# A change to a kernel

A Trainium2 kernel in raw Bass. Each change is traced through the code before it is run; then its result is given, and at the end why.

## The inputs

The reference program's inputs, by name, type and shape:

~~~text
L0_attn_x: float32 [16, 512, 256]
L0_attn_norm_w: float32 [256]
L0_attn_norm_b: float32 [256]
L0_attn_in_proj_w: float32 [1288, 256]
L0_attn_conv_w: float32 [768, 4]
L0_attn_conv_b: float32 [768]
L0_attn_dt_bias: float32 [8]
L0_attn_A_log: float32 [8]
L0_attn_D: float32 [8]
L0_attn_rms_w: float32 [512]
L0_attn_out_proj_w: float32 [256, 512]
L0_ffn_tile_sigs: float32 [8, 256]
L0_ffn_W: float32 [8, 256, 256]
L0_ffn_b: float32 [8, 256]
~~~

## The kernel

This version passes the check below. Parts that the changes do not touch are left out, as marked.

~~~python
import concourse.bass as bass
from concourse import mybir
from contextlib import ExitStack
import numpy as np
P = 128
SEQS, SEQ, DM = 16, 512, 256
TOK = SEQS * SEQ
NCH = TOK // P
CPS = SEQ // P
KT = DM // P
H, HD, NST = 8, 64, 128
DI = H * HD
ZT = DI // P
XT = (DI + 2 * NST) // P
DPROJ = 2 * DI + 2 * NST + H
TAPS = 4
# ... lines 17 to 20 left out
PARTS = 3
def program(nc, x, norm_w, norm_b, in_proj_w, conv_w, conv_b, dt_bias, A_log, D, rms_w, out_proj_w,
# ... lines 23 to 31 left out
    ctx = ExitStack()
    with ctx:
        def sem(name):
            return ctx.enter_context(nc.semaphore(name))
        def sbuf(stack, name, shape, dt=fp32):
            return stack.enter_context(nc.sbuf_tensor(name, shape, dt))
        bankL = ctx.enter_context(nc.psum_tensor("bankL", [P, 2 * 512], fp32))
        bank = [ctx.enter_context(nc.psum_tensor(f"bank{i}", [P, 512], fp32)) for i in range(6)]
        ident = sbuf(ctx, "ident", [P, P])
        ident_b = sbuf(ctx, "ident_b", [P, P], bf16)
        wz = sbuf(ctx, "w_in", [P, 2, KT, DPROJ], fp16)
        wo = sbuf(ctx, "w_out", [P, ZT, DM])
# ... lines 44 to 46 left out
        cw = sbuf(ctx, "cw", [P, XT, TAPS])
        cb = sbuf(ctx, "cb", [P, XT])
        D_bc = sbuf(ctx, "D_bc", [P, H])
        blk = sbuf(ctx, "blk", [PARTS * H, H, P], bf16)
        maskneg = sbuf(ctx, "maskneg", [P, P], bf16)
        norm_st = sbuf(ctx, "norm_st", [P, NCH, 2])
        dt_all = sbuf(ctx, "dt_all", [P, NCH, H])
        w_all = sbuf(ctx, "w_all", [P, NCH, H])
        ea_all = sbuf(ctx, "ea_all", [P, NCH, H])
        tot_all = sbuf(ctx, "tot_all", [P, NCH, H])
        pos_all = sbuf(ctx, "pos_all", [P, NCH], i32)
        epsc = sbuf(ctx, "epsc", [P, 1])
        mhalf = sbuf(ctx, "mhalf", [P, 8])
# ... lines 60 to 93 left out
        xg = sbuf(p1_stack, "xg", [P, 4, CPS, DM])
        x1g = sbuf(p1_stack, "x1g", [P, 2, CPS, DM])
        xTs = sbuf(p1_stack, "xTs", [P, 2, 2, KT, SEQ], fp16)
# ... lines 97 to 102 left out
        t = [sbuf(p2_stack, f"t{i}", [P, NCH * H]) for i in range(6)]
        csp = sbuf(p2_stack, "csp", [P, NCH, PARTS * H], bf16)
        csT = sbuf(p2_stack, "csT", [PARTS * H, TOK // 2], bf16)
        ohb = sbuf(p2_stack, "ohb", [P, NCH * E], bf16)
        keep = sbuf(p2_stack, "keep", [P, E, NCH])
        sm = sbuf(p2_stack, "sm", [P, 6, NCH])
        smi = sbuf(p2_stack, "smi", [P, E], i32)
        sx = sbuf(p2_stack, "sx", [P, 2, CPS, DM])
        idx = sbuf(p2_stack, "idx", [P, 2, CPS], i32)
        p2_stack.close()
        pre_stack.close()
        ffn_stack.close()
        xT = sbuf(ctx, "xT", [P, 2, 2, KT, SEQ], fp16)
        vraw = sbuf(ctx, "vraw", [P, XT, TAPS - 1 + SEQ])
        xc = sbuf(ctx, "xc", [P, 2, XT, SEQ])
        sz = sbuf(ctx, "sz", [P, 2, CPS, DI])
# ... lines 119 to 125 stand in the diff
        Sd = sbuf(ctx, "Sd", [P, DI])
        yo = sbuf(ctx, "yo", [P, DI])
        y = sbuf(ctx, "y", [P, 2, DI])
        ysq = sbuf(ctx, "ysq", [P, DI])
        ssq = sbuf(ctx, "ssq", [P, CPS])
        ms = sbuf(ctx, "ms", [P, CPS])
        rstd = sbuf(ctx, "rstd", [P, CPS])
        yT = sbuf(ctx, "yT", [P, ZT, P])
        xin = sbuf(ctx, "xin", [P, 2, CPS, DM])
        gin = sbuf(ctx, "gin", [P, 2, CPS, DM])
        gidx = sbuf(ctx, "gidx", [P, 2, CPS], i32)
        xn = sbuf(ctx, "xn", [P, CPS, DM])
        fo = sbuf(ctx, "fo", [P, 2, DM])
        ob = sbuf(ctx, "ob", [P, CPS, DM])
        csl = sbuf(ctx, "csl", [32, 2, SEQ], bf16)
        csr = sbuf(ctx, "csr", [32, 2, H, CPS, P], bf16)
        w_loaded, small_loaded, fw_loaded = sem("w_loaded"), sem("small_loaded"), [sem("fw_loaded0"), sem("fw_loaded1")]
        fb_loaded = sem("fb_loaded")
        const_ready, pstep = sem("const_ready"), sem("pool_setup_step")
        wtr_done, wtr_evac = sem("wtr_done"), sem("wtr_evac")
        wlink, bias_mm, nb_ready = sem("setup_vector_step"), sem("bias_mm"), sem("nb_ready")
        setup_done, zero_written, z_ready = sem("setup_done"), sem("zero_written"), sem("zeros_ready")
        x_loaded = [sem(f"x_loaded{r}") for r in range(4)]
        aggr_go, scatter_go, gather_go = sem("aggr_go"), sem("scatter_go"), sem("gather_go")
        stats, aggr, var_ready, rs_ready, x1_ready, xn_ready = (
            sem(n) for n in ("stats_done", "aggr_done", "var_ready", "rs_ready", "x1_ready", "xn_ready"))
        T_done, hi_ready, lo_ready, sc_done, sd_ready = (sem(n) for n in ("T_done", "hi_ready", "lo_ready", "sc_done", "sd_ready"))
        xT_stored = [sem(f"xT_stored{r}") for r in range(2)]
        vstep, softexp_in, softexp_out, a_ready, cs_mm, cs_copied, exps_done = (sem(n) for n in (
            "vstep", "softexp_in", "softexp_out", "a_ready", "cs_mm", "cs_copied", "exps_done"))
        csp_ready, csT_done, csT_evac, cs_stored = (sem(n) for n in ("csp_ready", "csT_done", "csT_evac", "cs_stored"))
        oh_ready, rank_mm, pos_ready = (sem(n) for n in ("oh_ready", "rank_mm", "pos_ready"))
        sx_ready, idx_ready = sem("sx_ready"), sem("idx_ready")
        scattered = [sem(f"scattered{r}") for r in range(2)]
        ft_loaded = [sem(f"ft_loaded{r}") for r in range(4)]
        fT_done, fhi, flo, fmm, fsilu = (sem(n) for n in ("fT_done", "ffn_hi", "ffn_lo", "ffn_mm", "ffn_silu"))
        g_stored = [sem(f"g_stored{r}") for r in range(4)]
        main_const = sem("main_const")
        xT_loaded = [sem(f"xT_loaded{b}") for b in range(2)]
        cs_loaded = [sem(f"cs_loaded{b}") for b in range(2)]
        xin_loaded = [sem(f"xin_loaded{b}") for b in range(2)]
        g_loaded = [sem(f"g_loaded{b}") for b in range(2)]
        inproj_done, inproj_evac, tap0, conv_step, xc_ready, sz_ready = (sem(n) for n in (
            "inproj_done", "inproj_evac", "tap0_ready", "conv_step", "xc_ready", "sz_ready"))
        xsT_done, xsT_evac, L_done, exp_done, B_done, B_evac, G_done = (sem(n) for n in (
            "xsT_done", "xsT_evac", "L_done", "exp_done", "B_done", "B_evac", "G_done"))
        yoff_done, yd_done, snew_done, yT_done, yT_evac, o_done = (sem(n) for n in (
# ... lines 173 to 180 stand in the diff
        N_SMALL = 16 * 11
        block = ctx.enter_context(nc.Block())
        @block.sync
        def _(sp):
            sp.dma_start(wrow[:, 0:10, :], in_proj_w[0:10 * P, :].rearrange("(m p) d -> p m d", p=P)).then_inc(w_loaded, 16)
            sp.dma_start(wrow[0:H, 10, :], in_proj_w[10 * P:DPROJ, :]).then_inc(w_loaded, 16)
            sp.dma_start(worow[:, :, :], out_proj_w.rearrange("(m p) c -> p m c", p=P)).then_inc(w_loaded, 16)
            sp.dma_start(sig[0:E, :], tile_sigs).then_inc(w_loaded, 16)
            with nc.allow_non_contiguous_dma(reason="small vectors by channel"):
# ... lines 190 to 192 left out
                sp.dma_start(cw[:, :, :], conv_w.rearrange("(m p) t -> p m t", p=P)).then_inc(small_loaded, 16)
# ... lines 194 to 196 left out
                sp.dma_start(D_bc[:, :], D.partition_broadcast(P)).then_inc(small_loaded, 16)
# ... lines 198 to 220 left out
            for half in range(2):
                sp.wait_ge(csT_evac, 4 * (half + 1))
                sp.dma_start(cs_d[:, half * TOK // 2:(half + 1) * TOK // 2], csT[:, :]).then_inc(cs_stored, 16)
                sp.wait_ge(cs_stored, 16 * (half + 1))
            for b in range(2):
                sp.wait_ge(scattered[b], 16 * CPS * SEQS // 2)
# ... lines 227 to 241 left out
            for b in range(2):
                sp.wait_ge(xT_stored[b], 16 * (SEQS // 2 + 1))
# ... lines 244 to 246 left out
            def load_rest(s, b):
                sp.dma_start(xin[:, b, :, :], x_g[s]).then_inc(xin_loaded[b], 16)
                src = cs_d.rearrange("r (s t) -> s r t", t=SEQ)[s]
                sp.dma_start(csl[0:PARTS * H, b, :], src).then_inc(cs_loaded[b], 16)
                sp.dma_start(csr[PARTS * H:PARTS * (H + 1), b, :, :, :].rearrange("o h c l -> o h (c l)"),
                             src.rearrange("(o h) t -> o h t", h=H)).then_inc(cs_loaded[b], 16)
# ... lines 253 to 255 left out
            def main_io(s, b, first, last):
                if not last:
                    if not first:
                        sp.wait_ge(fin_step, 12 * s)
# ... lines 260 to 263 left out
                if not first:
                    sp.wait_ge(fin_step, 12 * s)
# ... lines 266 to 273 left out
            sp.wait_ge(fin_step, 12 * SEQS)
            sp.dma_start(out_g[SEQS - 1], ob[:, :, :]).then_inc(out_stored, 16)
            sp.wait_ge(out_stored, 16 * SEQS)
        @block.gpsimd
        def _(pool):
# ... lines 279 to 314 left out
            pool.tensor_copy(ident_b[:, :], ident[:, :]).then_inc(const_ready, 1)
            def roots(q):
                for r in range(4):
                    pool.wait_ge(var_ready, 4 * q + r + 1)
                    pool.tensor_tensor(rs2[:, :, :], var2[:, :, :], mhalf[:, :].rearrange("p (c k) -> p c k", k=2), ALU.pow).then_inc(rs_ready, 1)
            with pool.Fori(0, 4) as q:
                roots(q)
            pool.wait_ge(sd_ready, SEQS)
            for b in range(2):
                pool.wait_ge(xT_stored[b], 16 * (SEQS // 2 + 1))
# ... lines 325 to 327 left out
            def scatter(q):
                for r in range(2):
# ... lines 330 to 332 left out
                    pool.sem_inc(scatter_go, 1)
                    for c in range(CPS):
                        pool.indirect_dma_start(out=sorted_d, out_offset=bass.IndirectOffsetOnAxis(ap=idx[:, r, c:c + 1], axis=0),
                                                in_=sx[:, r, c, :], in_offset=None).then_inc(scattered[r], 16)
            with pool.Fori(0, SEQS // 2) as q:
                scatter(q)
            for r in range(4):
                pool.wait_ge(g_stored[r], 16 * (FT // 4))
# ... lines 341 to 386 stand in the diff
            for k in range(KT):
                for m, (c0, cn) in enumerate(wcols):
                    act.wait_ge(wtr_done, n + 1)
                    act.activation(wT[:, k, c0:c0 + cn], bank[n % 2][:, 0:cn], ACT.Copy).then_inc(wtr_evac, 1)
                    n += 1
            act.wait_ge(small_loaded, 16 * 8)
            for kc in range(ZT):
                act.wait_ge(wtr_done, n + 1)
                act.activation(wo[:, kc, :], bank[n % 2][:, 0:DM], ACT.Identity, scale=rmsw[:, kc:kc + 1]).then_inc(wtr_evac, 1)
                n += 1
            act.wait_ge(wtr_done, n + 1)
            act.activation(neg[:, :, :], bank[n % 2][:, 0:KT * E].rearrange("p (k e) -> p k e", e=E), ACT.Copy).then_inc(wtr_evac, 1)
            act.activation(a_bc[:, :], a_bc[:, :], ACT.Exp).then_inc(setup_done, 1)
            def highs(q):
                for r in range(4):
# ... lines 402 to 404 left out
                    for k in range(KT):
                        act.activation(xTs[:, r % 2, 0, k, :], bank[2 * (r % 2) + k][:, :], ACT.Copy).then_inc(hi_ready, 1)
            act.sem_inc(xT_stored[0], 16)
            act.sem_inc(xT_stored[1], 16)
            with act.Fori(0, 4) as q:
                highs(q)
            act.wait_ge(softexp_in, 1)
            act.activation(t[1][:, :], t[1][:, :], ACT.Exp).then_inc(softexp_out, 1)
            act.wait_ge(cs_copied, 1)
            act.activation(ea_all[:, :, :].rearrange("p c h -> p (c h)"), t[2][:, :], ACT.Exp).then_inc(exps_done, 1)
            act.activation(tot_all[:, :, :].rearrange("p c h -> p (c h)"), bank[1][:, :], ACT.Exp).then_inc(exps_done, 1)
            act.activation(w_all[:, :, :].rearrange("p c h -> p (c h)"), bank[2][:, :], ACT.Exp).then_inc(exps_done, 1)
            for g in range(8):
# ... lines 418 to 420 left out
                act.activation(csT[:, (g % 4) * 1024:(g % 4 + 1) * 1024],
                               bank[3 + g % 2][0:PARTS * H, :].bitcast(bf16), ACT.Copy).then_inc(csT_evac, 1)
            def rows(q, first):
                for r in range(2):
                    if not first:
                        act.wait_ge(scattered[r], 16 * CPS * q)
                    act.activation(sx[:, r, :, :].rearrange("p c d -> p (c d)"),
                                   xn_all[:, bass.ts(2 * q + r, CPS), :].rearrange("p c d -> p (c d)"), ACT.Copy).then_inc(sx_ready, 1)
            rows(0, True)
            with act.Fori(1, SEQS // 2) as q:
                rows(q, False)
            def split_hi(n, r):
                act.wait_ge(fT_done, n + 1)
                act.activation(fxT[:, r % 2, 0, :, :], bank[r % 2][:, 0:DM].rearrange("p (k t) -> p k t", k=KT), ACT.Copy).then_inc(fhi, 1)
            def experts(q, more, first):
                for r in range(4):
                    n = 4 * q + r
                    if more or r < 3:
                        split_hi(n + 1, (r + 1) % 4)
                    act.wait_ge(fmm, n + 1)
                    if not first:
                        act.wait_ge(g_stored[r], 16 * q)
                    act.activation(gt[:, r, :], bank[2 + r % 2][:, 0:DM], ACT.Silu, scale=1.0 / WS).then_inc(fsilu, 1)
            split_hi(0, 0)
            experts(0, True, True)
            with act.Fori(1, FT // 4 - 1) as q:
                experts(q, True, False)
            experts(FT // 4 - 1, False, False)
            act.wait_ge(main_const, 3)
            for r in range(4):
                act.wait_ge(g_stored[r], 16 * (FT // 4))
# ... lines 452 to 458 stand in the diff
                    act.activation(xc[:, b, u, :], vraw[:, u, TAPS - 1:], ACT.Identity, bias=cb[:, u:u + 1],
# ... lines 460 to 507 stand in the diff
            def wl(ins):
                steps[0] += 1
                ins.then_inc(wlink, 1)
                dve.wait_ge(wlink, steps[0])
            for k in range(KT):
                dve.wait_ge(fw_loaded[k], 16)
                wl(nc.vector.tensor_scalar(fw[:, 0, k, :, :], fstage[:, :, :], WS, None, ALU.mult))
                wl(nc.vector.scalar_tensor_tensor(fw[:, 1, k, :, :].rearrange("p e d -> p (e d)"), fstage[:, :, :].rearrange("p e d -> p (e d)"),
                                                  WS, fw[:, 0, k, :, :].rearrange("p e d -> p (e d)"), ALU.mult, ALU.subtract))
# ... lines 517 to 519 left out
            wl(nc.vector.tensor_scalar(f2(fb[0:64, :, :]), f2(fstage[0:64, :, :]), WS, None, ALU.mult))
            wl(nc.vector.scalar_tensor_tensor(f2(fb[32:64, :, :]), f2(fstage[32:64, :, :]), WS, f2(fb[32:64, :, :]), ALU.mult, ALU.subtract))
            dve.wait_ge(small_loaded, 16 * 8)
            for k in range(KT):
                last = nc.vector.tensor_scalar(nbrep[:, k, :], ones[:, :], nwb[:, 1, k:k + 1], WS, ALU.mult, ALU.mult)
            last.then_inc(nb_ready, 1)
            wl(nc.vector.tensor_scalar(nw64[:, :], nwb[:, 0, :], WS, None, ALU.mult))
            dve.wait_ge(wtr_evac, 2 * NW)
            for k in range(KT):
                wl(nc.vector.tensor_scalar(wz[:, 0, k, :], wT[:, k, :], nw64[:, k:k + 1], None, ALU.mult))
                wl(nc.vector.scalar_tensor_tensor(wz[:, 1, k, :], wT[:, k, :], nw64[:, k:k + 1], wz[:, 0, k, :], ALU.mult, ALU.subtract))
            dve.wait_ge(wtr_evac, 2 * NW + ZT + 1)
# ... lines 532 to 542 left out
            nc.vector.tensor_scalar(a_bc[:, :], a_bc[:, :], -1.0, None, ALU.mult).then_inc(setup_done, 1)
            def norm(q):
                for r in range(4):
# ... lines 546 to 551 left out
                    dve.sem_inc(aggr_go, 1)
# ... lines 553 to 557 left out
                    nc.vector.tensor_scalar(var2[:, :, 1:2], mv[:, :, 1:2], 1.0 + EPS, EPS * EPS, ALU.mult, ALU.add).then_inc(var_ready, 1)
# ... lines 559 to 583 left out
            dve.wait_ge(sd_ready, SEQS)
            for b in range(2):
                dve.wait_ge(xT_stored[b], 16 * (SEQS // 2 + 1))
            link(nc.vector.tensor_scalar(c3(t[0][:, :]), sd_all[:, :, H:2 * H], 1.0 / WS, None, ALU.mult))
            link(nc.vector.tensor_tensor(c3(t[0][:, :]), c3(t[0][:, :]), bc(dtb[:, :]), ALU.add))
            nc.vector.scalar_tensor_tensor(t[1][:, :], t[0][:, :], -1.0, t[0][:, :], ALU.mult, ALU.min).then_inc(softexp_in, 1)
# ... lines 590 to 600 left out
            nc.vector.tensor_tensor(c3(t[0][:, :]), dt_all[:, :, :], bc(a_bc[:, :]), ALU.mult).then_inc(a_ready, 1)
# ... lines 602 to 605 left out
            part = lambda k: csp[:, :, k * H:(k + 1) * H]
# ... lines 607 to 611 left out
            nc.vector.tensor_tensor(part(2), c3(t[3][:, :]), c3(t[4][:, :]), ALU.subtract).then_inc(csp_ready, 1)
# ... lines 613 to 640 left out
            for half in range(2):
                f0 = half * (FT // 2)
                link(nc.vector.tensor_tensor(tv, t[5][:, f0:f0 + FT // 2].unsqueeze(2).to_broadcast([P, FT // 2, E]),
                                             sm[:, 3, 0:E].unsqueeze(1).to_broadcast([P, FT // 2, E]), ALU.is_ge))
                link(nc.vector.tensor_reduce(t[4][:, f0:f0 + FT // 2], tv, AX.X, ALU.add))
            link(nc.vector.tensor_scalar(t[4][:, 0:FT], t[4][:, 0:FT], float(E - 1), None, ALU.min))
            nc.vector.tensor_copy(te[:, :], t[4][:, 0:FT]).then_inc(pos_ready, 1)
            def slots(q, first):
                for r in range(2):
                    if not first:
                        dve.wait_ge(scattered[r], 16 * CPS * q)
                    nc.vector.tensor_copy(idx[:, r, :], pos_all[:, bass.ts(2 * q + r, CPS)]).then_inc(idx_ready, 1)
            slots(0, True)
            with dve.Fori(1, SEQS // 2) as q:
                slots(q, False)
            def lows(q):
                for r in range(4):
                    n = 4 * q + r
                    dve.wait_ge(fhi, n + 1)
                    nc.vector.tensor_tensor(fxT[:, r % 2, 1, :, :], bank[r % 2][:, 0:DM].rearrange("p (k t) -> p k t", k=KT),
                                            fxT[:, r % 2, 0, :, :], ALU.subtract).then_inc(flo, 1)
            with dve.Fori(0, FT // 4) as q:
                lows(q)
            for r in range(4):
                dve.wait_ge(g_stored[r], 16 * (FT // 4))
            dve.wait_ge(cs_stored, 32)
# ... lines 667 to 743 stand in the diff
            mm, tr = nc.tensor.matmul, nc.tensor.transpose
            pe.wait_ge(const_ready, 1)
            pe.wait_ge(w_loaded, 64)
            n = 0
            for k in range(KT):
                for m, (c0, cn) in enumerate(wcols):
                    if n >= 2:
                        pe.wait_ge(wtr_evac, n - 1)
                    tr(bank[n % 2][:, 0:cn], wrow[0:cn, m, k * P:(k + 1) * P], ident[0:cn, 0:cn]).then_inc(wtr_done, 1)
                    n += 1
            for kc in range(ZT):
                pe.wait_ge(wtr_evac, n - 1)
                for m in range(KT):
                    last = tr(bank[n % 2][:, m * P:(m + 1) * P], worow[:, m, kc * P:(kc + 1) * P], ident[:, :])
# ... lines 758 to 760 left out
            for k in range(KT):
                last = tr(bank[n % 2][:, k * E:(k + 1) * E], sig[0:E, k * P:(k + 1) * P], ident[0:E, 0:E])
# ... lines 763 to 765 left out
            for k in range(KT):
                mm(bank[2][:, :], nbrep[:, k, :], wT[:, k, 0:DI], start=(k == 0), stop=(k == KT - 1))
# ... lines 768 to 804 left out
            mm(bank[1][:, :], ones_b[:, :], ohb[:, :], start=True, stop=True).then_inc(rank_mm, 1)
# ... lines 806 to 833 left out
            with pe.Fori(1, FT // 4 - 1) as q:
# ... lines 835 to 837 left out
            def in_proj(s, b, u, first):
                if u == 0:
                    pe.wait_ge(xT_loaded[b], 8 * (s - b) + 16)
                if not (first and u < 2):
                    pe.wait_ge(inproj_evac, 10 * s + u - 1)
                o = bank[u % 2][:, :]
                i = 0
                if u >= XT:
                    mm(o, pick[:, :], zbias[:, :], start=True, stop=False)
                for k in range(KT):
                    for a, w in ((0, 0), (1, 0), (0, 1)):
                        i += 1
                        if u < XT:
                            last = mm(o, wz[:, w, k, DI + u * P:DI + (u + 1) * P], xT[:, b, a, k, :], start=(i == 1), stop=(i == 3 * KT))
                        else:
                            c = u - XT
                            last = mm(o, xT[:, b, a, k, c * P:(c + 1) * P], wz[:, w, k, 0:DI], start=False, stop=(i == 3 * KT))
                last.then_inc(inproj_done, 1)
# ... lines 856 to 931 stand in the diff
    return a[:, bass.ds(n, 1), k:k + 1].rearrange("p o k -> p (o k)") if not isinstance(n, int) else a[:, n, k:k + 1]
def row_of(a, n):
    return a[:, bass.ds(n, 1), :].rearrange("p o d -> p (o d)") if not isinstance(n, int) else a[:, n, :]
_INS = ["L0_attn_x", "L0_attn_norm_w", "L0_attn_norm_b", "L0_attn_in_proj_w", "L0_attn_conv_w", "L0_attn_conv_b", "L0_attn_dt_bias",
        "L0_attn_A_log", "L0_attn_D", "L0_attn_rms_w", "L0_attn_out_proj_w", "L0_ffn_tile_sigs", "L0_ffn_W", "L0_ffn_b"]
def kernel(**inputs):
# ... lines 938 to 945 left out
    out = nc.dram_tensor("out_0", (SEQS, SEQ, DM), mybir.dt.float32, kind="ExternalOutput").ap()
# ... lines 947 to 949 left out
~~~

## The check

Each version is built for the chip and then run in the instruction-level simulator with its race detector on. The run must end, and the outputs must be finite and agree with the reference within bounds. A version can fail by a data race, a semaphore race, a deadlock, NaN or inf, wrong values, a read of memory that it has not written, or a refusal by the build. The simulator fills memory that was never written with NaN and refuses most reads of bytes that still belong to an earlier tile.

## Change 1, to the kernel above

~~~diff
--- before.py
+++ after.py
@@ -119,7 +119,7 @@
         Em = sbuf(ctx, "Em", [P, 2, H, P])
         xsT = sbuf(ctx, "xsT", [P, 2, DI])
         Xdt = sbuf(ctx, "Xdt", [P, 2, DI])
-        Xw = sbuf(ctx, "Xw", [P, DI])
+        Xw = sbuf(ctx, "Xw", [P, 2, DI])
         xD = sbuf(ctx, "xD", [P, 2, DI])
         BT = sbuf(ctx, "BT", [P, NST])
         S = sbuf(ctx, "S", [P, DI])
@@ -173,8 +173,8 @@
             "yoff_done", "yd_done", "snew_done", "yT_done", "yT_evac", "o_done"))
         X_ready, M_ready, yo_ready, y_raw, S_ready, fin_step = (sem(n) for n in (
             "X_ready", "M_ready", "yo_ready", "y_raw", "S_ready", "fin_step"))
-        Xw_ready, xD_ready, Sd_ready, yoD_ready, gated, sq_done, ms_ready, rstd_ready, gidx_ready, xn_done = (sem(n) for n in (
-            "Xw_ready", "xD_ready", "Sd_ready", "yoD_ready", "gated", "sq_done", "ms_ready", "rstd_ready", "gidx_ready", "xn_done"))
+        Xw_ready, xD_ready, Sd_ready, yD_ready, gated, sq_done, ms_ready, rstd_ready, gidx_ready, xn_done = (sem(n) for n in (
+            "Xw_ready", "xD_ready", "Sd_ready", "yD_ready", "gated", "sq_done", "ms_ready", "rstd_ready", "gidx_ready", "xn_done"))
         out_stored = sem("out_stored")
         NW = 11
         wcols = [(i * P, min(P, DPROJ - i * P)) for i in range(NW)]
@@ -341,46 +341,59 @@
             pool.wait_ge(cs_stored, 32)
             pool.memset(vraw[:, :, 0:TAPS - 1], 0.0).then_inc(main_const, 1)
             pool.memset(csl[:, :, :], 1.0).then_inc(main_const, 1)
-            def gather(s, b, first):
-                if not first:
-                    pool.wait_ge(fin_step, 12 * (s - 1))
-                pool.tensor_copy(gidx[:, b, :], pos_all[:, bass.ts(s, CPS)]).then_inc(gidx_ready, 1)
-                pool.wait_ge(gidx_ready, s + 1)
-                pool.sem_inc(gather_go, 1)
-                for c in range(CPS):
+            def x_products(s, c):
+                n = 4 * s + c
+                hb = lambda a: a.unsqueeze(2).to_broadcast([P, H, HD])
+                xs3 = xsT[:, c % 2, :].rearrange("p (h d) -> p h d", d=HD)
+                pool.wait_ge(xsT_evac, n + 1)
+                if c < CPS - 1:
+                    pool.tensor_tensor(Xw[:, c % 2, :].rearrange("p (h d) -> p h d", d=HD), xs3, hb(w_of(w_all, n)), ALU.mult).then_inc(Xw_ready, 1)
+                pool.tensor_tensor(xD[:, c % 2, :].rearrange("p (h d) -> p h d", d=HD), xs3, hb(D_bc[:, :]), ALU.mult).then_inc(xD_ready, 1)
+                if c in (1, 2):
+                    pool.wait_ge(S_ready, 3 * s + c)
+                    pool.tensor_tensor(Sd[:, :].rearrange("p (h d) -> p h d", d=HD), S[:, :].rearrange("p (h d) -> p h d", d=HD),
+                                       hb(w_of(tot_all, n)), ALU.mult).then_inc(Sd_ready, 1)
+            def root(n, c):
+                pool.wait_ge(sq_done, n + 1)
+                pool.tensor_tensor(ms[:, c:c + 1], ssq[:, c:c + 1], epsc[:, :], ALU.add).then_inc(ms_ready, 1)
+                pool.wait_ge(ms_ready, n + 1)
+                pool.tensor_tensor(rstd[:, c:c + 1], ms[:, c:c + 1], mhalf[:, 0:1], ALU.pow).then_inc(rstd_ready, 1)
+            def gather(s, b, chunks, fin):
+                if chunks[0] == 0:
+                    if fin is not None:
+                        pool.wait_ge(fin_step, fin)
+                    pool.tensor_copy(gidx[:, b, :], pos_all[:, bass.ts(s, CPS)]).then_inc(gidx_ready, 1)
+                    pool.wait_ge(gidx_ready, s + 1)
+                    pool.sem_inc(gather_go, 1)
+                for c in chunks:
                     pool.indirect_dma_start(out=gin[:, b, c, :], out_offset=None, in_=gate_d,
                                             in_offset=bass.IndirectOffsetOnAxis(ap=gidx[:, b, c:c + 1], axis=0)).then_inc(g_loaded[b], 16)
-            def main(s, b, first, second):
-                gather(s, b, first or second)
+            def main(s, b, first, more):
                 for c in range(CPS):
                     n = 4 * s + c
-                    hb = lambda a: a.unsqueeze(2).to_broadcast([P, H, HD])
-                    xs3 = xsT[:, c % 2, :].rearrange("p (h d) -> p h d", d=HD)
-                    pool.wait_ge(xsT_evac, n + 1)
-                    pool.tensor_tensor(xD[:, c % 2, :].rearrange("p (h d) -> p h d", d=HD), xs3, hb(D_bc[:, :]), ALU.mult).then_inc(xD_ready, 1)
-                    if c < CPS - 1:
-                        pool.tensor_tensor(Xw[:, :].rearrange("p (h d) -> p h d", d=HD), xs3, hb(w_of(w_all, n)), ALU.mult).then_inc(Xw_ready, 1)
-                    if c in (1, 2):
-                        pool.wait_ge(S_ready, 3 * s + c)
-                        pool.tensor_tensor(Sd[:, :].rearrange("p (h d) -> p h d", d=HD), S[:, :].rearrange("p (h d) -> p h d", d=HD),
-                                           hb(w_of(tot_all, n)), ALU.mult).then_inc(Sd_ready, 1)
+                    if not (first and c == 0):
+                        root(n - 1, (c - 1) % CPS)
+                    pool.wait_ge(y_raw, n + 1)
                     if c > 0:
-                        pool.wait_ge(yo_ready, 3 * s + c)
-                        pool.wait_ge(xD_ready, n + 1)
-                        pool.tensor_tensor(yo[:, :], yo[:, :], xD[:, c % 2, :], ALU.add).then_inc(yoD_ready, 1)
-                    pool.wait_ge(y_raw, n + 1)
+                        pool.tensor_tensor(y[:, c % 2, :], y[:, c % 2, :], xD[:, c % 2, :], ALU.add).then_inc(yD_ready, 1)
+                        pool.wait_ge(yD_ready, 3 * s + c)
                     if c == 0:
                         pool.wait_ge(sz_ready, s + 1)
                     pool.tensor_tensor(y[:, c % 2, :], y[:, c % 2, :], sz[:, b, c, :], ALU.mult).then_inc(gated, 1)
-                    pool.wait_ge(sq_done, n + 1)
-                    pool.tensor_tensor(ms[:, c:c + 1], ssq[:, c:c + 1], epsc[:, :], ALU.add).then_inc(ms_ready, 1)
-                    pool.wait_ge(ms_ready, n + 1)
-                    pool.tensor_tensor(rstd[:, c:c + 1], ms[:, c:c + 1], mhalf[:, 0:1], ALU.pow).then_inc(rstd_ready, 1)
-            main(0, 0, True, False)
-            main(1, 1, False, True)
-            with pool.Fori(1, SEQS // 2) as p:
-                main(2 * p, 0, False, False)
-                main(2 * p + 1, 1, False, False)
+                    if c < CPS - 1:
+                        x_products(s, c + 1)
+                    elif more:
+                        x_products(s + 1, 0)
+                    if more and c > 0:
+                        gather(s + 1, 1 - b, ((), (0,), (1,), (2, 3))[c], None if first else 12 * s)
+            gather(0, 0, (0, 1, 2, 3), None)
+            x_products(0, 0)
+            main(0, 0, True, True)
+            with pool.Fori(0, SEQS // 2 - 1) as p:
+                main(2 * p + 1, 1, False, True)
+                main(2 * p + 2, 0, False, True)
+            main(SEQS - 1, 1, False, False)
+            root(NCH - 1, CPS - 1)
         @block.scalar
         def _(act):
             n = 0
@@ -452,7 +465,7 @@
             def evac(s, b, u, first):
                 act.wait_ge(inproj_done, 10 * s + u + 1)
                 if u < XT:
-                    if u == 0 and not first:
+                    if not first:
                         act.wait_ge(conv_step, 18 * s)
                     act.activation(vraw[:, u, TAPS - 1:], bank[u % 2][:, :], ACT.Identity, bias=xbias[:, u:u + 1], scale=1.0 / WS).then_inc(inproj_evac, 1)
                     act.wait_ge(inproj_evac, 10 * s + u + 1)
@@ -460,48 +473,51 @@
                                    scale=cw[:, u, TAPS - 1:TAPS]).then_inc(tap0, 1)
                 else:
                     act.activation(sz[:, b, u - XT, :], bank[u % 2][:, :], ACT.Copy, scale=1.0 / WS).then_inc(inproj_evac, 1)
-            def silus(s, b):
+            def silu_x(s, b):
                 act.wait_ge(conv_step, 18 * (s + 1))
                 act.activation(xc[:, b, :, :], xc[:, b, :, :], ACT.Silu).then_inc(xc_ready, 1)
+            def silu_z(s, b):
                 act.wait_ge(inproj_evac, 10 * (s + 1))
                 act.activation(sz[:, b, :, :], sz[:, b, :, :], ACT.Silu).then_inc(sz_ready, 1)
-            def yT_out(n):
-                act.wait_ge(yT_done, n + 1)
-                act.activation(yT[:, :, :].rearrange("p k t -> p (k t)"), bank[5][:, :], ACT.Copy).then_inc(yT_evac, 1)
-            def main(s, b, first, last):
+            def front(n, c):
+                act.wait_ge(xsT_done, n + 1)
+                act.activation(xsT[:, c % 2, :], bank[2][:, :], ACT.Copy).then_inc(xsT_evac, 1)
+                act.wait_ge(L_done, n + 1)
+                act.activation(Em[:, c % 2, :, :].rearrange("p h l -> p (h l)"), bankL[:, :], ACT.Exp).then_inc(exp_done, 1)
+            def main(s, b, first, more, more2):
                 for c in range(CPS):
                     n = 4 * s + c
-                    act.wait_ge(xsT_done, n + 1)
-                    act.activation(xsT[:, c % 2, :], bank[2][:, :], ACT.Copy).then_inc(xsT_evac, 1)
-                    if c == 1:
+                    if c < CPS - 1 or more:
+                        front(n + 1, (c + 1) % CPS)
+                    for ds, bb, u in units(c, b, more, more2):
+                        evac(s + ds, bb, u, False)
+                    if c == 0:
                         if not first:
                             act.wait_ge(fin_step, 12 * s)
                         act.wait_ge(xin_loaded[b], 8 * (s - b) + 16)
-                        for cc in range(CPS):
-                            act.activation(xn[:, cc, :], xin[:, b, cc, :], ACT.Identity, bias=st_of(norm_st, 4 * s + cc, 1),
-                                           scale=st_of(norm_st, 4 * s + cc, 0)).then_inc(xn_done, 1)
-                    act.wait_ge(L_done, n + 1)
-                    act.activation(Em[:, c % 2, :, :].rearrange("p h l -> p (h l)"), bankL[:, :], ACT.Exp).then_inc(exp_done, 1)
-                    act.wait_ge(B_done, n + 1)
-                    act.activation(BT[:, :], bank[4][:, 0:NST], ACT.Copy).then_inc(B_evac, 1)
-                    if not (first and c == 0):
-                        yT_out(n - 1)
-                    if not last:
-                        for u in ((0, 1, 2), (3, 4, 5), (6, 7), (8, 9))[c]:
-                            evac(s + 1, 1 - b, u, False)
+                    act.activation(xn[:, c, :], xin[:, b, c, :], ACT.Identity, bias=st_of(norm_st, n, 1), scale=st_of(norm_st, n, 0)).then_inc(xn_done, 1)
+                    if c == 2 and more:
+                        silu_z(s + 1, 1 - b)
                     act.wait_ge(gated, n + 1)
                     act.activation(ysq[:, :], y[:, c % 2, :], ACT.Square, scale=float(DI ** -0.5), accum_out=ssq[:, c:c + 1]).then_inc(sq_done, 1)
-                if not last:
-                    silus(s + 1, 1 - b)
+                    act.wait_ge(yT_done, n + 1)
+                    act.activation(yT[:, :, :].rearrange("p k t -> p (k t)"), bank[2][:, :], ACT.Copy).then_inc(yT_evac, 1)
+                    if c == 2 and more:
+                        silu_x(s + 1, 1 - b)
             for u in range(XT + CPS):
                 evac(0, 0, u, True)
-            silus(0, 0)
-            main(0, 0, True, False)
-            with act.Fori(0, SEQS // 2 - 1) as p:
-                main(2 * p + 1, 1, False, False)
-                main(2 * p + 2, 0, False, False)
-            main(SEQS - 1, 1, False, True)
-            yT_out(NCH - 1)
+            silu_x(0, 0)
+            silu_z(0, 0)
+            for u in range(2):
+                evac(1, 1, u, False)
+            front(0, 0)
+            main(0, 0, True, True, True)
+            with act.Fori(0, SEQS // 2 - 2) as p:
+                main(2 * p + 1, 1, False, True, True)
+                main(2 * p + 2, 0, False, True, True)
+            main(SEQS - 3, 1, False, True, True)
+            main(SEQS - 2, 0, False, True, False)
+            main(SEQS - 1, 1, False, False, False)
         @block.vector
         def _(dve):
             steps = [0]
@@ -667,77 +683,90 @@
             for b in range(2):
                 last = nc.vector.tensor_copy(csr[0:PARTS * H, b, :, :, :], blk[:, :, :].unsqueeze(2).to_broadcast([PARTS * H, H, CPS, P]))
             last.then_inc(main_const, 1)
-            def conv(s, b, g):
-                for tap in range(1, TAPS):
-                    for i in range(3):
-                        m = 3 * g + i
-                        if tap == 1:
-                            dve.wait_ge(tap0, 6 * s + m + 1)
-                        else:
-                            dve.wait_ge(conv_step, 18 * s + 9 * g + 3 * (tap - 2) + i + 1)
-                        nc.vector.scalar_tensor_tensor(xc[:, b, m, :], vraw[:, m, TAPS - 1 - tap:TAPS - 1 - tap + SEQ],
-                                                       cw[:, m, TAPS - 1 - tap:TAPS - tap], xc[:, b, m, :], ALU.mult, ALU.add).then_inc(conv_step, 1)
+            def conv(s, b, g, part):
+                for tap, i in ((1, 0), (1, 1), (2, 0), (2, 1), (3, 0), (3, 1))[3 * part:3 * part + 3]:
+                    m = 2 * g + i
+                    if tap == 1:
+                        dve.wait_ge(tap0, 6 * s + m + 1)
+                    else:
+                        dve.wait_ge(conv_step, 18 * s + 6 * g + 2 * (tap - 2) + i + 1)
+                    nc.vector.scalar_tensor_tensor(xc[:, b, m, :], vraw[:, m, TAPS - 1 - tap:TAPS - 1 - tap + SEQ],
+                                                   cw[:, m, TAPS - 1 - tap:TAPS - tap], xc[:, b, m, :], ALU.mult, ALU.add).then_inc(conv_step, 1)
             def finish(s, b, c):
                 n = 4 * s + c
                 i = c % 2
                 dve.wait_ge(o_done, n + 1)
                 dve.wait_ge(rstd_ready, n + 1)
+                dve.wait_ge(xn_done, n + 1)
                 if c == 0:
-                    dve.wait_ge(xn_done, 4 * (s + 1))
                     dve.wait_ge(g_loaded[b], 32 * (s - b) + 64)
                     dve.wait_ge(xin_loaded[b], 8 * (s - b) + 16)
                     if not (isinstance(s, int) and s == 0):
                         dve.wait_ge(out_stored, 16 * s)
-                nc.vector.scalar_tensor_tensor(fo[:, i, :], bank[2][:, 0:DM], rstd[:, c:c + 1], xn[:, c, :], ALU.mult, ALU.add).then_inc(fin_step, 1)
+                nc.vector.scalar_tensor_tensor(fo[:, i, :], bank[3][:, 2 * P:], rstd[:, c:c + 1], xn[:, c, :], ALU.mult, ALU.add).then_inc(fin_step, 1)
                 dve.wait_ge(fin_step, 3 * n + 1)
                 nc.vector.tensor_tensor(fo[:, i, :], fo[:, i, :], gin[:, b, c, :], ALU.mult).then_inc(fin_step, 1)
                 dve.wait_ge(fin_step, 3 * n + 2)
                 nc.vector.tensor_tensor(ob[:, c, :], fo[:, i, :], xin[:, b, c, :], ALU.add).then_inc(fin_step, 1)
-            def main(s, b, first, last):
+            h3 = lambda a: a.rearrange("p (h d) -> p h d", d=HD)
+            hb = lambda a: a.unsqueeze(2).to_broadcast([P, H, HD])
+            def x_dt(n, c):
+                dve.wait_ge(B_done, n + 1)
+                nc.vector.tensor_copy(BT[:, :], bank[3][:, P:2 * P]).then_inc(B_evac, 1)
+                dve.wait_ge(xsT_evac, n + 1)
+                nc.vector.tensor_tensor(h3(Xdt[:, c % 2, :]), h3(xsT[:, c % 2, :]), hb(w_of(dt_all, n)), ALU.mult).then_inc(X_ready, 1)
+            def decay_CB(n, c):
+                dve.wait_ge(exp_done, n + 1)
+                nc.vector.scalar_tensor_tensor(Em[:, c % 2, :, :], Em[:, c % 2, :, :], 1.0, bank[3][:, 0:P].unsqueeze(1).to_broadcast([P, H, P]),
+                                               ALU.min, ALU.mult).then_inc(M_ready, 1)
+            def main(s, b, first, more):
                 for c in range(CPS):
                     n = 4 * s + c
-                    h3 = lambda a: a.rearrange("p (h d) -> p h d", d=HD)
-                    hb = lambda a: a.unsqueeze(2).to_broadcast([P, H, HD])
-                    dve.wait_ge(xsT_evac, n + 1)
-                    if not (first and c < 2):
-                        dve.wait_ge(yd_done, n - 1)
-                    nc.vector.tensor_tensor(h3(Xdt[:, c % 2, :]), h3(xsT[:, c % 2, :]), hb(w_of(dt_all, n)), ALU.mult).then_inc(X_ready, 1)
-                    dve.wait_ge(exp_done, n + 1)
-                    dve.wait_ge(G_done, n + 1)
-                    nc.vector.scalar_tensor_tensor(Em[:, c % 2, :, :], Em[:, c % 2, :, :], 1.0, bank[3][:, 0:P].unsqueeze(1).to_broadcast([P, H, P]),
-                                                   ALU.min, ALU.mult).then_inc(M_ready, 1)
-                    if not (first and c == 0):
-                        if c == 0:
-                            finish(s - 1, 1 - b, CPS - 1)
-                        else:
-                            finish(s, b, c - 1)
                     if c > 0:
                         dve.wait_ge(yoff_done, 3 * s + c)
                         nc.vector.tensor_tensor(h3(yo[:, :]), h3(bank[5][:, :]), hb(w_of(ea_all, n)), ALU.mult).then_inc(yo_ready, 1)
-                    if not last:
-                        if c in (1, 2):
-                            conv(s + 1, 1 - b, c - 1)
-                    dve.wait_ge(yd_done, n + 1)
-                    if c > 0:
-                        dve.wait_ge(yoD_ready, 3 * s + c)
+                        dve.wait_ge(yd_done, n + 1)
+                        dve.wait_ge(yo_ready, 3 * s + c)
                         nc.vector.tensor_tensor(y[:, c % 2, :], bank[4][:, :], yo[:, :], ALU.add).then_inc(y_raw, 1)
                     else:
+                        dve.wait_ge(yd_done, n + 1)
                         dve.wait_ge(xD_ready, n + 1)
                         nc.vector.tensor_tensor(y[:, c % 2, :], bank[4][:, :], xD[:, c % 2, :], ALU.add).then_inc(y_raw, 1)
                     if c < CPS - 1:
                         dve.wait_ge(snew_done, 3 * s + c + 1)
                         if c == 0:
-                            nc.vector.tensor_copy(S[:, :], bank[2][:, :]).then_inc(S_ready, 1)
+                            nc.vector.tensor_copy(S[:, :], bank[5][:, :]).then_inc(S_ready, 1)
                         else:
                             dve.wait_ge(Sd_ready, 2 * s + c)
-                            nc.vector.tensor_tensor(S[:, :], bank[2][:, :], Sd[:, :], ALU.add).then_inc(S_ready, 1)
-            conv(0, 0, 0)
-            conv(0, 0, 1)
-            main(0, 0, True, False)
+                            nc.vector.tensor_tensor(S[:, :], bank[5][:, :], Sd[:, :], ALU.add).then_inc(S_ready, 1)
+                    nxt = c < CPS - 1 or more
+                    conv_now = more and c < 3
+                    late = c == CPS - 1
+                    if late and not first_chunk(first, c):
+                        finish(s, b, c - 1)
+                    if nxt:
+                        x_dt(n + 1, (c + 1) % CPS)
+                    if conv_now:
+                        conv(s + 1, 1 - b, c, 0)
+                    if nxt:
+                        decay_CB(n + 1, (c + 1) % CPS)
+                    if not late and not first_chunk(first, c):
+                        if c == 0:
+                            finish(s - 1, 1 - b, CPS - 1)
+                        else:
+                            finish(s, b, c - 1)
+                    if conv_now:
+                        conv(s + 1, 1 - b, c, 1)
+            for g in range(3):
+                for part in range(2):
+                    conv(0, 0, g, part)
+            x_dt(0, 0)
+            decay_CB(0, 0)
+            main(0, 0, True, True)
             with dve.Fori(0, SEQS // 2 - 1) as p:
-                main(2 * p + 1, 1, False, False)
-                main(2 * p + 2, 0, False, False)
-            main(SEQS - 1, 1, False, True)
+                main(2 * p + 1, 1, False, True)
+                main(2 * p + 2, 0, False, True)
+            main(SEQS - 1, 1, False, False)
             finish(SEQS - 1, 1, CPS - 1)
         @block.tensor
         def _(pe):
@@ -856,76 +885,91 @@
             def yT_in(n, c):
                 pe.wait_ge(gated, n + 1)
                 for k in range(ZT):
-                    last = tr(bank[5][:, k * P:(k + 1) * P], y[:, c % 2, k * P:(k + 1) * P], ident[:, :])
+                    last = tr(bank[2][:, k * P:(k + 1) * P], y[:, c % 2, k * P:(k + 1) * P], ident[:, :])
                 last.then_inc(yT_done, 1)
-            def out_proj(n):
+            def out_proj(n, first):
                 pe.wait_ge(yT_evac, n + 1)
+                if not first:
+                    pe.wait_ge(fin_step, 3 * n - 2)
                 for k in range(ZT):
-                    last = mm(bank[2][:, 0:DM], yT[:, k, :], wo[:, k, :], start=(k == 0), stop=(k == ZT - 1))
+                    last = mm(bank[3][:, 2 * P:], yT[:, k, :], wo[:, k, :], start=(k == 0), stop=(k == ZT - 1))
                 last.then_inc(o_done, 1)
-            def main(s, b, first, last_seq):
+            def x_by_token(n, b, c, s, head):
+                if c == 0:
+                    pe.wait_ge(xc_ready, s + 1)
+                if not head:
+                    pe.wait_ge(xsT_evac, n)
+                    if not (isinstance(n, int) and n < 2):
+                        pe.wait_ge(yT_evac, n - 1)
+                for k in range(ZT):
+                    last = tr(bank[2][:, k * P:(k + 1) * P], xc[:, b, k, c * P:(c + 1) * P], ident[:, :])
+                last.then_inc(xsT_done, 1)
+            def decay_and_CB(n, b, c, s, head):
+                tok = slice(c * P, (c + 1) * P)
+                if not head:
+                    pe.wait_ge(exp_done, n)
+                if c == 0:
+                    pe.wait_ge(cs_loaded[b], 16 * (s - b) + 32)
+                for half in range(2):
+                    hs = slice(half * 4, half * 4 + 4)
+                    o = bankL[:, half * 512:(half + 1) * 512]
+                    mm(o, csl[0:PARTS * H + PARTS, b, tok], csr[0:PARTS * H + PARTS, b, hs, c, :], start=True, stop=False)
+                    last = mm(o, ident_b[:, :], maskneg[:, :].unsqueeze(1).to_broadcast([P, 4, P]), start=False, stop=True)
+                last.then_inc(L_done, 1)
+                if not head:
+                    pe.wait_ge(M_ready, n)
+                mm(bank[3][:, 0:P], xc[:, b, ZT, tok], xc[:, b, ZT + 1, tok], start=True, stop=True)
+                tr(bank[3][:, P:2 * P], xc[:, b, ZT, tok], ident[:, :]).then_inc(B_done, 1)
+            def main(s, b, first, more, more2):
                 for c in range(CPS):
                     n = 4 * s + c
                     tok = slice(c * P, (c + 1) * P)
-                    head = first and c == 0
-                    if c == 0:
-                        pe.wait_ge(xc_ready, s + 1)
-                    else:
+                    if c > 0:
                         pe.wait_ge(S_ready, 3 * s + c)
-                    if c == 0 and not first:
-                        pe.wait_ge(fin_step, 3 * (n - 1) - 2)
-                    for k in range(ZT):
-                        last = tr(bank[2][:, k * P:(k + 1) * P], xc[:, b, k, tok], ident[:, :])
-                    last.then_inc(xsT_done, 1)
-                    if not head:
-                        pe.wait_ge(exp_done, n)
-                    if c == 0:
-                        pe.wait_ge(cs_loaded[b], 16 * (s - b) + 32)
-                    for half in range(2):
-                        hs = slice(half * 4, half * 4 + 4)
-                        o = bankL[:, half * 512:(half + 1) * 512]
-                        mm(o, csl[0:PARTS * H + PARTS, b, tok], csr[0:PARTS * H + PARTS, b, hs, c, :], start=True, stop=False)
-                        last = mm(o, ident_b[:, :], maskneg[:, :].unsqueeze(1).to_broadcast([P, 4, P]), start=False, stop=True)
-                    last.then_inc(L_done, 1)
-                    if not head:
-                        pe.wait_ge(y_raw, n)
-                    tr(bank[4][:, 0:NST], xc[:, b, ZT, tok], ident[:, :]).then_inc(B_done, 1)
-                    if not head:
-                        pe.wait_ge(M_ready, n)
-                    mm(bank[3][:, 0:P], xc[:, b, ZT, tok], xc[:, b, ZT + 1, tok], start=True, stop=True).then_inc(G_done, 1)
-                    if not head:
-                        yT_in(n - 1, (c - 1) % 2)
-                    if not last_seq:
-                        for u in ((0, 1, 2), (3, 4, 5), (6, 7), (8, 9))[c]:
-                            in_proj(s + 1, 1 - b, u, False)
-                    if not head:
-                        pe.wait_ge(xsT_evac, n + 1)
-                        out_proj(n - 1)
-                    if c > 0:
                         mm(bank[5][:, :], xc[:, b, ZT + 1, tok], S[:, :], start=True, stop=True).then_inc(yoff_done, 1)
-                    pe.wait_ge(B_evac, n + 1)
                     pe.wait_ge(X_ready, n + 1)
                     pe.wait_ge(M_ready, n + 1)
                     for h in range(H):
                         last = mm(bank[4][:, h * HD:(h + 1) * HD], Em[:, c % 2, h, :], Xdt[:, c % 2, h * HD:(h + 1) * HD], start=True, stop=True)
                     last.then_inc(yd_done, 1)
                     if c < CPS - 1:
+                        x_by_token(n + 1, b, c + 1, s, False)
                         pe.wait_ge(Xw_ready, 3 * s + c + 1)
-                        if not head:
-                            pe.wait_ge(fin_step, 3 * (n - 1) + 1)
-                        else:
-                            pe.wait_ge(xsT_evac, n + 1)
-                        mm(bank[2][:, :], BT[:, :], Xw[:, :], start=True, stop=True).then_inc(snew_done, 1)
+                        pe.wait_ge(B_evac, n + 1)
+                        if c > 0:
+                            pe.wait_ge(yo_ready, 3 * s + c)
+                        mm(bank[5][:, :], BT[:, :], Xw[:, c % 2, :], start=True, stop=True).then_inc(snew_done, 1)
+                        decay_and_CB(n + 1, b, c + 1, s, False)
+                    if not first_chunk(first, c):
+                        out_proj(n - 1, first and c == 1)
+                    for ds, bb, u in units(c, b, more, more2):
+                        in_proj(s + ds, bb, u, False)
+                    if c == CPS - 1 and more:
+                        x_by_token(n + 1, 1 - b, 0, s + 1, False)
+                        decay_and_CB(n + 1, 1 - b, 0, s + 1, False)
+                    if c < CPS - 1 or more:
+                        pe.wait_ge(xsT_evac, n + 2)
+                    yT_in(n, c)
             for u in range(XT + CPS):
                 in_proj(0, 0, u, True)
-            main(0, 0, True, False)
-            with pe.Fori(0, SEQS // 2 - 1) as p:
-                main(2 * p + 1, 1, False, False)
-                main(2 * p + 2, 0, False, False)
-            main(SEQS - 1, 1, False, True)
-            yT_in(NCH - 1, (CPS - 1) % 2)
-            pe.wait_ge(fin_step, 3 * (NCH - 2) + 1)
-            out_proj(NCH - 1)
+            for u in range(2):
+                in_proj(1, 1, u, False)
+            x_by_token(0, 0, 0, 0, True)
+            decay_and_CB(0, 0, 0, 0, True)
+            main(0, 0, True, True, True)
+            with pe.Fori(0, SEQS // 2 - 2) as p:
+                main(2 * p + 1, 1, False, True, True)
+                main(2 * p + 2, 0, False, True, True)
+            main(SEQS - 3, 1, False, True, True)
+            main(SEQS - 2, 0, False, True, False)
+            main(SEQS - 1, 1, False, False, False)
+            out_proj(NCH - 1, False)
+def units(c, b, more, more2):
+    if c == CPS - 1:
+        return [(2, b, u) for u in (0, 1)] if more2 else []
+    return [(1, 1 - b, u) for u in ((2, 3, 4), (5, 6, 7), (8, 9))[c]] if more else []
+def first_chunk(first, c):
+    return first and c == 0
 def w_of(a, n):
     return a[:, bass.ds(n, 1), :].rearrange("p o h -> p (o h)") if not isinstance(n, int) else a[:, n, :]
 def st_of(a, n, k):
~~~

### Trace

1. The hunks, in order.
 - Buffers: `Xw` grows from [P, DI] to [P, 2, DI], which adds 2048 bytes per partition.
 - Semaphores: `yoD_ready` becomes `yD_ready`. `G_done` stays declared but loses its increment and its wait.
 - Pool: `x_products`, `root`, `gather` and `main` are re-cut. `root` runs one chunk late, and xD is added to `y` instead of `yo`.
 - Act: `evac` waits on `conv_step` for every u < XT. `silus` is split, `front` runs one chunk ahead, the BT copy leaves, and yT comes out of bank 2.
 - DVE: conv goes to three groups of two with two parts each. BT is copied here from bank 3, and S comes from bank 5.
 - PE: bank 2 holds xsT and yT, bank 3 holds G, B^T and out_proj, bank 4 holds yd, and bank 5 holds yoff and snew. `in_proj` runs two units into sequence s+2.

2. Counts of `in_proj` and `evac`. Units for s+1 are u=2..9 in chunks 0..2 and u=0,1 of s+2 in chunk 3. The prologue gives sequence 0 all ten units and sequence 1 units 0 and 1, so order stays s-major. In chunk 3, `units` returns (2, b, u), and s+2 has parity b. `in_proj` waits `inproj_evac >= 10*s+u-1`, the evacuation of the unit two earlier in bank u%2. The pair agrees. For sequence 1 u=0 the wait is 9, which is unit 8 of sequence 0, also bank 0. The last trips: main(SEQS-2) has more2 False, and main(SEQS-1) has more False. The loop of SEQS//2-2 = 6 trips covers 1..12, then 13, 14 and 15. The DVE and Pool loops of 7 trips cover 1..14, then 15.

3. Overwrite of `vraw` and `xc`. `evac(s+2, b, 0)` waits `conv_step >= 18*(s+2)`, the convs of sequences 0..s+1, done in chunks 0..2 of main(s). It also writes `xc[:, b, 0..1]` while main(s) chunk 3 may still read `xc[:, b]`. Are those reads ordered? PE reads of `xc[:, b, 0..1, tok3]` occur in `x_by_token` for chunk 3, issued in main chunk 2. `in_proj(s+2,u=0)` follows on PE, its `inproj_done` comes later, and matmuls complete in program order by the Trainium skill's TensorE page. Act's `evac` waits that `inproj_done`, and `front(n+1)` before it waits `xsT_done`. Units 4 and 5 (`ZT`, `ZT+1`) of buffer b are written by `evac(s+2, b, 4..5)` in main(s+1), after the yoff read of chunk 3 on PE. That closes.

4. `xT` buffer. `in_proj(s+2, b, 0)` waits `xT_loaded[b] >= 8*(s+2-b)+16`. The load of s+2 into xT[:, b] needs `in_proj(s)` finished, in `main_io`, whose xT loading lines, among 260-263, are left out. The printed part of `main_io` has `if not last: if not first: sp.wait_ge(fin_step, 12 * s)` and a later wait `fin_step, 12*s`.
 Can that wait for the load deadlock now? If xT for s+2 is issued only after a `fin_step` that belongs to a chunk beyond this wait, it cycles. In the old code, `in_proj(s+1)` ran in main(s), so xT(s+1) had to be issued by `fin_step` about 12*s-3: finish(s-1, 3) came on DVE before yoff of chunk 1, while PE's in_proj(s+1) in chunk 0 preceded out_proj(n-1) for s-1's last chunk. So old xT(s+1) could not wait on 12*s. Hence the left-out lines load xT on something else, `inproj_done` most likely, but they are not printed.

5. Cycle test on xin and cs loads. `load_rest(s+1)` appears after `fin_step >= 12*s`, the finish of s-1 chunk 3. In the new DVE order, that finish sits in main(s) chunk 0, after `x_dt` and `decay_CB` for chunk 1. The consumer `decay_and_CB(n+1, ..., 0, s+1)` waits `cs_loaded[1-b]` in chunk 3 of main(s). `csl[1-b]` was last read by s-1 chunk 3, complete before then. Closes.
 But SP order matters: main_io(s) blocks on `fin_step 12*s` at its first printed line, before lines 260-263. If xT(s+2) is issued in main_io(s+1), SP needs `fin_step >= 12*(s+1)`, which is finish(s, 3), run in main(s+1). PE asks for xT(s+2) in main(s) chunk 3, ahead of `x_by_token` for s+1 and ahead of out_proj(4s+3).

6. Which trip issues xT(s+2)? The old code demanded xT(s+1) in main(s) chunk 0, before out_proj of s-1 chunk 3, so `fin_step` could be at most 12*s-3 then. An issue of xT(s+1) behind `fin_step >= 12*s` would already have hung the passing version. Hence xT(s+1) is issued no later than main_io(s-1), behind `fin_step >= 12*(s-1)`. So xT(s+2) is issued by main_io(s), behind 12*s, which chunk 0 of main(s) reaches. The new demand in chunk 3 is met if any other wait there is `inproj_done >= 10*(s+1)` or smaller, which units (8, 9) of chunk 2 satisfy. This closes on the printed order.

7. PE, bank 2. `x_by_token(n+1)` waits `xsT_evac >= n+1` and `yT_evac >= n`, the evacuation of yT(n-1). `yT_in(n)` waits `xsT_evac >= n+2`. `out_proj(n-1)` waits `yT_evac >= n`. Act overwrites `yT` with chunk n after `yT_done >= n+1`, later on PE than out_proj(n-1). In n = 0, `x_by_token(1)` skips the yT wait, as nothing was there. Closes.

8. PE, bank 3 holds three regions. G and B^T(n+1) wait `M_ready >= n+1`. DVE copies BT(n) before decay_CB(n), so that wait covers it. out_proj(n-1) writes columns 256..511. Can DVE read bank 3 while PE writes it, a bank conflict?
 - DVE's reads are x_dt's BT copy, decay_CB and finish.
 - After `decay_and_CB(n+1)`, PE goes on to out_proj(n-1) in the same bank. The waits there are `yT_evac >= n` and `fin_step >= 3*(n-1)-2`, the first step of finish(n-2).
 - Neither names x_dt(n+1) or decay_CB(n+1). `B_done` for n+1 is already up, so DVE may run `tensor_copy(BT, bank[3][:, P:2P])` while PE runs out_proj's matmuls.
 Take n=1: PE has posted `B_done` = 3, then starts out_proj(0) when `yT_evac` >= 1. DVE, having made S from `snew_done`, waits `B_done >= 3` and copies. Both touch bank 3 on all four quadrants. The PSUM page states that any two engines on one bank × quadrant collide even at disjoint columns.

9. Could another wait hold PE apart? `yT_evac(n-1)` is earlier than `yd(n)`, so it is long satisfied. out_proj is four matmuls of 256 columns, while DVE at that moment does `y_raw`, S, then BT. DVE's x_dt(n+1) and decay_CB(n+1) depend on `B_done` and `exp_done`, never on `o_done`. In the other direction finish waits `o_done`, but only for itself. So no semaphore orders out_proj(n-1) against the BT read or the decay_CB read of chunk n+1.

10. Does the old code have the same form? There, bank 3 held G alone, with `G_done` before the read and `M_ready` before the write. Bank 2 was ordered by `fin_step` and `xsT_evac`, bank 4 by `B_evac`, and bank 5 by `yT_evac` against yoff through Act order. Every bank was exclusive in time, so the sharing of bank 3 is new. Whether the simulator's detector works by bank or by address is not settled by the Trainium skill; the listed class includes a bank conflict.

11. Bank 5: snew waits `yo_ready` for c > 0, and yoff(c) waits `S_ready`, the read of the previous snew. Closes. Bank 4: yd(n+1) needs `y_raw(n)`. Its waits are `X_ready >= n+2` and `M_ready >= n+2`; DVE issues x_dt(n+1) after y_raw(n), and its decay_CB(n+1) completion follows on a strict FIFO queue. For c=0 the same order holds. Closes.

12. Pool: `Xw` slot c%2 is rewritten two chunks later at the earliest, after `xsT_evac`. For n+1, snew(n-1) precedes the transpose PE posts for it. `xD` slot (c+1)%2 was read by the y add of n-1, which `yD_ready` waits for, or by DVE before `y_raw`. `y` slot reuse by DVE at n follows `yT_in(n-2)` on PE, ahead of yd(n). `ssq` is read by root(n) before Act's square four chunks on. These close.

13. Weighing: the deadlock question closes as far as printed. The clear fault is bank 3, where out_proj(n-1) writes against DVE's reads of B^T and G for n+1 with no order between them. It is met in main(0), c = 1. The forecast is a PSUM bank conflict reported as a data race, tempered by the chance that the detector compares bytes only, since the columns are disjoint.

Verdict before the run: it fails with a data race (chance of passing: 40 in 100).

### Result

The version failed with a data race.

~~~text
PsumBankConflict: PSUM bank conflict (core 0): DVE READ(bank3) and the earlier PE WRITE(bank3) both use PSUM bank 5, partitions 0-31, and nothing orders them: the earlier instruction is PE instruction #1428 and engine DVE is only synchronized with PE instructions through #1424.
Prior Instruction I-4221 :  PE Matmult out=[dt.float32@bank3_set+256:[[512, 128], [1, 256]]] in=[dt.float32@w_out_set+768:[[1024, 128], [1, 256]], dt.float32@yT_set+384:[[512, 128], [1, 128]]] start_tensor_calc=False stop_tensor_calc=True tile_size=(128, 128) tile_position=(0, 0)  update:S[o_done]++1
Current Instruction I-2426 : DVE TensorCopy wait:S[B_done]>=3 out=[dt.float32@BT_set:[[128, 128], [1, 128]]] in=[dt.float32@bank3_set+128:[[512, 128], [1, 128]]]  update:S[B_evac]++1
~~~

## Trying a fix

Step 8 found it: PE #1428, beyond #1424, is `out_proj(0)`'s fourth matmul; DVE's `B_done>=3` copy is chunk 2's. PE must wait `M_ready` before `out_proj`. The reverse slip is in chunk 3: `decay_and_CB(n + 1)` can overwrite bank 3 during `finish(n - 1)`'s read, so it needs `fin_step`.

~~~diff
--- before.py
+++ after.py
@@ -942,4 +942,6 @@
                         decay_and_CB(n + 1, b, c + 1, s, False)
                     if not first_chunk(first, c):
+                        if c < CPS - 1:
+                            pe.wait_ge(M_ready, n + 2)
                         out_proj(n - 1, first and c == 1)
                     for ds, bb, u in units(c, b, more, more2):
@@ -947,4 +949,5 @@
                     if c == CPS - 1 and more:
                         x_by_token(n + 1, 1 - b, 0, s + 1, False)
+                        pe.wait_ge(fin_step, 3 * n - 2)
                         decay_and_CB(n + 1, 1 - b, 0, s + 1, False)
                     if c < CPS - 1 or more:
~~~

`M_ready >= n + 2` follows both DVE reads of chunk n+1; `fin_step >= 3 * n - 2` is the first step of `finish(n - 1)`. Neither should deadlock: `decay_CB(n + 1)` precedes `finish(n - 1)` in chunks 0 to 2 and needs only earlier `in_proj` units, and chunk 3 finishes before `x_dt`. In chunks 1 and 2 `yo_ready` orders the other overwrite. The first fault came early, so a later race, or the unprinted `xT` load, remains the main risk. Chance of passing: 82 in 100.

The patched version passed the check.

The run confirms that the two waits together pass; it was not run on a chip. The `M_ready` wait cures the reported fault. The `fin_step` hunk was never tested alone, though the code shows its need: nothing else holds `decay_and_CB` behind `finish(n - 1)` in chunk 3. Given up is overlap: in chunks 0 to 2, `out_proj` and later PE work wait for `decay_CB(n + 1)`, behind the first `conv` part where one runs; in chunk 3, `decay_and_CB(n + 1)` waits for the first step of `finish(n - 1)`.

## Why change 1 failed

The deciding rule is in the message and in the Trainium skill's PSUM page: two engines on one bank and quadrant at the same time collide, at disjoint columns too, so something must order them. In the main loop before the change, bank 3 held only G, guarded by `G_done` and `M_ready`.

A chip is exposed too: by the PSUM page an overlap raises `PSUM_COLLISION` and corrupts reads. How often they overlap was not run.

The trace in hindsight. The forecast was right. Steps 8 and 9 decided it.

Step 8's "After `decay_and_CB(n+1)`, PE goes on to out_proj(n-1)" is false at `c == CPS - 1`, where `out_proj` comes first. Step 9's "no semaphore orders" is false there too: `late` runs `finish(s, b, c - 1)`, with its `o_done` wait, before `x_dt`. In that chunk the open pair is the reverse one, `finish`'s read against the next `decay_and_CB`, which step 8 lists but does not test.

Step 9's "`yT_evac(n-1)` is earlier than `yd(n)`" is false: yd(n) has no such wait; for c < 3 the later `x_by_token(n+1)` waits `yT_evac >= n`.

Step 10's "through Act order" is false: old `out_proj` waited `yT_evac` on PE before yoff.

Steps 4 to 6 rested on left-out lines; the patched version ran to its end, so no deadlock over them showed. The result settles step 10's doubt: for two engines in PSUM, the checker goes by bank and partitions.

To carry over. When a change packs a second matmul result into a PSUM bank that another engine reads, check each write against every read that shares a 32-partition quadrant of that bank, at disjoint columns too, and do so for each position in the loop where the issue order differs.
